# A change to a kernel

A Trainium2 kernel in raw Bass. Each change is traced through the code before it is run; then its result is given, and at the end why.

## The inputs

The reference program's inputs, by name, type and shape:

~~~text
x: float32 [4, 512, 512]
ctx_2048: float32 [4, 512, 512]
g_xattn: float32 [2]
g_ffn: float32 [2]
L0_xattn_Wi: float32 [1536, 16]
L0_xattn_bi: float32 [16]
L0_xattn_Wf: float32 [1536, 16]
L0_xattn_bf: float32 [16]
L0_xattn_ln_scale: float32 [512]
L0_ffn_gate_cp: float32 [8134]
L0_ffn_up_cp: float32 [8134]
L0_ffn_down_cp: float32 [8134]
L1_ffn_gate_w: float32 [2048, 512]
L1_ffn_up_w: float32 [2048, 512]
L1_ffn_down_w: float32 [512, 2048]
~~~

## The kernel

This version passes the check below. Parts that the changes do not touch are left out, as marked.

~~~python
from contextlib import ExitStack
import concourse.bass as bass
from concourse import mybir
import numpy as np
F32 = mybir.dt.float32
F16 = mybir.dt.float16
BF16 = mybir.dt.bfloat16
U32 = mybir.dt.uint32
U8 = mybir.dt.uint8
I32 = mybir.dt.int32
ALU = mybir.AluOpType
ACT = mybir.ActivationFunctionType
# ... lines 13 to 15 left out
P = 128
B, S, D = 4, 512, 512
# ... lines 18 to 22 left out
VW = DH + 1
INTER = 2048
KI = INTER // P
def scoped(nc, used):
    def sem(name):
        used.append(nc.alloc_semaphore(name))
        return used[-1]
    return sem
class Tally:
    def __init__(self, eng, sem, it, per):
        self.eng, self.sem, self.it, self.per, self.n = eng, sem, it, per, 0
    def inc(self, ins):
        self.n += 1
        ins.then_inc(self.sem, 1)
    def wait(self):
        self.eng.wait_ge(self.sem, self.it * self.per + self.n)
    def done(self):
        assert self.n == self.per, self.n
# ... lines 41 to 47 left out
    own = np.where(p // DH == c // VW, np.float32(DH ** -0.5), np.float32(0))
# ... lines 49 to 56 left out
PEAKS_FIRST = 11
PEAK_HEADS = {2: (0, 1, 4, 8, 13, 14, 15), 3: (1, 4, 8, 13, 14, 15)}
GROUPS = NH // HG
ROWS_G = P // B
def mlstm_phase(nc, A, X, tg, CST, idf, idb, idh, spline, peaks, ROOM, used, stack):
    def sb(name, shape, dt=F32):
        return stack.enter_context(nc.sbuf_tensor(name, shape, dt))
    def ps(name):
        return stack.enter_context(nc.psum_tensor(name, [P, 512], F32))
    sem = scoped(nc, used)
# ... lines 67 to 77 left out
    TM = sb("TM", [P, 17, B, NH])
# ... lines 79 to 93 left out
    EPS = sb("EPS", [P, 3])
    T = [ps("T0")]
# ... lines 96 to 107 left out
    def QT(b):
# ... lines 109 to 131 left out
    with nc.Block() as block:
        @block.sync
        def _(sp):
# ... lines 135 to 156 left out
            for b in range(B):
# ... lines 158 to 170 left out
                else:
                    done = PEAKS_FIRST + 2 + sum(len(PEAK_HEADS[i]) for i in range(2, b))
# ... lines 173 to 227 left out
        def _(act):
# ... lines 229 to 283 left out
            for b in range(B):
                for h in range(NH):
# ... lines 286 to 289 left out
                    for c in range(NC):
                        ins = nc.scalar.activation(DD[:, n % 4, c * P:(c + 1) * P], E[n % 2][:, c * P:(c + 1) * P], ACT.Exp,
                                                   bias=TM[:, 13 + c, b, h:h + 1])
# ... lines 293 to 308 left out
        def _(pe):
# ... lines 310 to 380 left out
            def weigh(n):
# ... lines 382 to 386 left out
                for c in range(NC):
                    at = (2 * c + jj) * VW
# ... lines 389 to 441 left out
        def _(v):
# ... lines 443 to 464 left out
            def own(ins):
                n_own[0] += 1
                ins.then_inc(dve_own, 1)
            def owned():
                v.wait_ge(dve_own, n_own[0])
# ... lines 470 to 643 left out
N_CTRL = int(D * INTER / 128.9)
RUNS = N_FLAT // P
RC = RUNS // P
SUB = 512
POLY = 4
# ... lines 649 to 657 left out
PIECES = 5
# ... lines 659 to 664 left out
ROWS_C = INTER // CLASSES
# ... lines 666 to 681 left out
ROW_ORDER = np.concatenate([c[0] for c in row_classes()])
# ... lines 683 to 693 left out
    for at, part in ((CT_HIGH, high), (CT_LOW, high), (CT_AGAIN, low)):
        out[at:at + PIECES * POLY] = part
    return out
def class_constants():
# ... lines 698 to 702 left out
    for c, (rows, knots, centre, regions, raw) in enumerate(row_classes()):
        at = slice(c * ROWS_C, (c + 1) * ROWS_C)
# ... lines 705 to 725 left out
    index = ROW_ORDER.reshape(INTER // P, P).T
# ... lines 727 to 731 left out
def class_windows(cps):
    _, i = spline_grid()
    base = i.reshape(INTER, D)[ROW_ORDER, 0]
    at = np.clip(base[:, None] - 1 + np.arange(2 * POLY)[None, :], 0, N_CTRL - 1)
# ... lines 736 to 744 left out
def spline_constants():
# ... lines 746 to 750 left out
    order = down_order()
# ... lines 752 to 761 left out
def windows(cp):
    _, i = spline_grid()
    base = i[np.arange(RUNS) * P][down_order()]
    at = np.clip(base[None, :] - 1 + np.arange(5)[:, None], 0, N_CTRL - 1)
    return np.ascontiguousarray(np.asarray(cp)[at].reshape(5, P, RC).transpose(1, 0, 2))
class SplineCoefficients:
    def __init__(self, nc, A, SCL, CO, scratch, stack):
        def sb(name, shape, dt=F32):
            return stack.enter_context(nc.sbuf_tensor(name, shape, dt))
        self.A, self.SCL, self.CO, self.scratch = A, SCL, CO, scratch
# ... lines 772 to 780 left out
        self.SC = sb("SC", [P, 3])
        self.loaded, self.mx_ready, self.all_max, self.parts_ready, self.parts_stored, self.own = (
            nc.alloc_semaphore("k_" + n) for n in ("loaded", "mx", "all_max", "parts", "parts_stored", "own"))
# ... lines 784 to 790 left out
    def store(self, sp):
# ... lines 792 to 799 left out
    def vector_steps(self, v):
        WIN, CPW, COEF, CCOEF, TMP, CF, CO, PB, MX, MXA, SC, SCL = (
            self.WIN, self.CPW, self.COEF, self.CCOEF, self.TMP, self.CF, self.CO, self.PB, self.MX, self.MXA, self.SC, self.SCL)
        own, parts_ready = Tally(v, self.own, 0, 0), self.parts_ready
        def step(ins):
            own.inc(ins)
            own.wait()
# ... lines 807 to 847 left out
CLASS_UNITS = 2 * INTER // SUB
# ... lines 849 to 857 left out
def spline_phase(nc, A, X, tg, CO, MV, RS, GW, W2, idf, scratch, natural, nat_stored, IDX, idx_loaded, features, quantiser, WF, used, stack):
    def sb(name, shape, dt=F32):
        return stack.enter_context(nc.sbuf_tensor(name, shape, dt))
    sem = nc.alloc_semaphore
# ... lines 862 to 871 left out
    EPS = sb("EPSW", [P, 1])
    PS = [stack.enter_context(nc.psum_tensor(f"SP{i}", [P, SUB], F32)) for i in range(6)]
    T = [stack.enter_context(nc.psum_tensor(f"ST{i}", [P, SUB], F32)) for i in range(2)]
# ... lines 875 to 881 left out
    def chunk(j):
# ... lines 883 to 893 left out
    with nc.Block() as block:
# ... lines 895 to 940 left out
        def _(act):
# ... lines 942 to 955 left out
            for u in range(UNITS_W):
# ... lines 957 to 975 left out
                if u == SCALE_UNIT:
                    act.wait_ge(mv_ready, TILES)
                    nc.scalar.activation(SD[:, 2 * NC:TILES], MV[:, 2 * NC:TILES, 1], ACT.Sqrt, bias=EPS[:, 0:1]).then_inc(sd_ready, 1)
# ... lines 979 to 1020 left out
        def _(v):
# ... lines 1022 to 1028 left out
            for j in range(CHUNKS):
                if j == 6:
                    features.low(v, 0, range(0, 2), T)
                if j == 2:
                    v.wait_ge(sd_ready, 1)
                    v.reciprocal(RS[:, 0:NC], SD[:, 0:NC]).then_inc(eps_ready, 1)
# ... lines 1035 to 1039 left out
                v.tensor_tensor(CT[CT_LOW:CT_LOW + n, t, cols], chunk(j)[0:n, :], CT[CT_HIGH:CT_HIGH + n, t, cols],
                                ALU.subtract).then_inc(ct_rest, 1)
# ... lines 1042 to 1045 left out
            for u in range(UNITS_W):
# ... lines 1047 to 1050 left out
                at = u % (INTER // SUB) if u < CLASS_UNITS else u - CLASS_UNITS
                mask = (MKC if u < CLASS_UNITS else MK)[:, :].bitcast(U8)[:, at * SUB:(at + 1) * SUB]
                v.copy_predicated(WF[0:rows(u), u % 4, :], mask, unit(u)[1][0:rows(u), :]).then_inc(wf_selected, 1)
                if u in STATS_UNITS:
                    n = STATS_UNITS.index(u) + NC
# ... lines 1056 to 1062 left out
                if u in NORM_UNITS:
                    half = NORM_UNITS.index(u)
                    if half == 0:
                        v.wait_ge(sd_ready, 2)
                        v.reciprocal(RS[:, NC:2 * NC], SD[:, NC:2 * NC]).then_inc(eps_ready, 1)
                        v.wait_ge(eps_ready, 3)
                    features.norm(v, 1, range(2 * half, 2 * half + 2))
                if u in TURN_UNITS:
                    features.low(v, 1, [TURN_UNITS.index(u)], T)
# ... lines 1072 to 1075 left out
                if u == SCALE_UNIT:
                    quantiser.scales(v)
            v.wait_ge(sd_ready, 3)
            v.reciprocal(RS[:, 2 * NC:TILES], SD[:, 2 * NC:TILES]).then_inc(eps_ready, 1)
            v.wait_ge(eps_ready, 4)
BLK = 32
QT = 1024
QTILES = D * INTER // (P * QT)
def rounded(v, own, src, val, mag, inv, nb):
    blocks = lambda a: a.rearrange("p (n k) -> p n k", k=BLK)
    wide = lambda a: a.unsqueeze(2).to_broadcast([P, nb, BLK])
    own.inc(v.tensor_tensor(blocks(val), blocks(src), wide(inv), ALU.mult))
    own.wait()
    yield
    own.inc(v.tensor_scalar(mag.bitcast(U32), val.bitcast(U32), 0x7F800000, None, ALU.bitwise_and))
    own.wait()
    own.inc(v.tensor_scalar(mag, mag, 2.0 ** -6, 1.5 * 2.0 ** 20, ALU.max, ALU.mult))
    own.wait()
    yield
    own.inc(v.tensor_tensor(val, val, mag, ALU.add))
    own.wait()
    own.inc(v.tensor_tensor(val, val, mag, ALU.subtract))
    own.wait()
def quantise(v, own, src, val, mag, inv, scale, nb):
    yield from rounded(v, own, src, val, mag, inv, nb)
    yield
    blocks = val.rearrange("p (n k) -> p n k", k=BLK)
    own.inc(v.tensor_tensor(blocks, blocks, scale.unsqueeze(2).to_broadcast([P, nb, BLK]), ALU.mult))
    own.wait()
def quantised_layout(ws):
    gate_up = [w.reshape(2, INTER // (2 * P), P, KD, P).transpose(3, 0, 2, 1, 4) for w in ws[:2]]
# ... lines 1107 to 1113 stand in the diff
    def __init__(self, nc, A, AM, MXA, stack):
        self.raw, self.AM, self.MXA = A["ffn1_weights"], AM, MXA
        self.VAL = stack.enter_context(nc.sbuf_tensor("VALP", [P, 2, QT], F32))
        self.MX = stack.enter_context(nc.sbuf_tensor("MXQ", [P, 3], F32))
        self.raw_loaded = [nc.alloc_semaphore(f"p_raw{i}") for i in range(2)]
        self.peak_ready, self.mx_ready, self.all_max = (nc.alloc_semaphore("p_" + n) for n in ("peak", "mx", "all_max"))
    def transfers(self, sp, first, last):
        for n in range(first, last):
            if n >= 2:
                sp.wait_ge(self.peak_ready, n - 1)
            sp.dma_start(self.VAL[:, n % 2, :], self.raw[n]).then_inc(self.raw_loaded[n % 2], 16)
    def peak(self, v, n):
        v.wait_ge(self.raw_loaded[n % 2], 16 * (n // 2 + 1))
        v.tensor_reduce(self.AM[:, n, :], self.VAL[:, n % 2, :].rearrange("p (m k) -> p m k", k=BLK), AX.X, ALU.max,
                        apply_absolute_value=True).then_inc(self.peak_ready, 1)
    def largest_here(self, v):
        v.wait_ge(self.peak_ready, Q_TILES)
        v.tensor_reduce(self.MX[:, :], self.AM[:, :, :].rearrange("p (t q) k -> p t (q k)", t=3), AX.X,
                        ALU.max).then_inc(self.mx_ready, 1)
    def largest(self, pool):
        pool.wait_ge(self.mx_ready, 1)
        pool.partition_all_reduce(self.MXA[:, :], self.MX[:, :], P, RMAX).then_inc(self.all_max, 1)
# ... lines 1136 to 1142 stand in the diff
        for i in range(STEPS):
            span = STEPS if s < STAGES - 1 else STEPS - 5
# ... lines 1145 to 1169 stand in the diff
        sp.dma_start(self.VAL[:, n % Q_SLOTS, :], self.raw[n]).then_inc(self.raw_loaded[n % Q_SLOTS], 16)
    def keep(self, sp, n):
        sp.wait_ge(self.ql_ready, n + 1)
        sp.dma_start(self.store[n].rearrange("a p c -> p a c"), self.Q[:, n % 2, :, :]).then_inc(self.stored[n % 2], 16)
    def kept(self, sp):
        for s in range(2):
            sp.wait_ge(self.stored[s], 16 * (Q_TILES // 2))
    def scales(self, v):
        n = [0]
        def step(ins):
            n[0] += 1
            ins.then_inc(self.scale_own, 1)
            v.wait_ge(self.scale_own, n[0])
        v.wait_ge(self.all_max, 1)
# ... lines 1184 to 1218 stand in the diff
        pool.tensor_tensor(blocks, blocks, self.AM[:, n, :].unsqueeze(2).to_broadcast([P, QT // BLK, BLK]),
                           ALU.mult).then_inc(self.val_ready, 1)
    def low(self, pool, n):
        pool.wait_ge(self.qh_ready, n + 1)
        pool.tensor_tensor(self.Q[:, n % 2, 1, :], self.VAL[:, n % Q_SLOTS, :], self.Q[:, n % 2, 0, :],
                           ALU.subtract).then_inc(self.ql_ready, 1)
    def high(self, act, n):
        act.wait_ge(self.val_ready, n + 1)
        if n >= 2:
            act.wait_ge(self.stored[n % 2], 16 * (n // 2))
        self.nc.scalar.copy(self.Q[:, n % 2, 0, :], self.VAL[:, n % Q_SLOTS, :]).then_inc(self.qh_ready, 1)
# ... lines 1230 to 1232 left out
class Features:
    def __init__(self, nc, A, X, MV, RS, idf, kept, WL, stack):
        def sb(name, shape, dt=F32):
            return stack.enter_context(nc.sbuf_tensor(name, shape, dt))
        self.nc, self.A, self.X, self.MV, self.RS, self.idf, self.kept_at = nc, A, X, MV, RS, idf, kept
# ... lines 1238 to 1249 left out
    def near(self, b, at):
        step = D // KD // CLASSES
        at += (b % 2) * FEATURE_ROWS
        return bass.AP(self.kept_at.tensor, at * 2 * S, [[2 * S, WIDTH], [S, 2], [step * 2 * S, CLASSES], [1, S]])
# ... lines 1254 to 1273 left out
    def norm(self, v, b, cs):
        for c in cs:
# ... lines 1276 to 1278 left out
            v.tensor_scalar(self.XN[:, c, :], self.X[:, n, :], self.MV[:, n, 0:1], self.RS[:, n:n + 1],
                            ALU.subtract, ALU.mult).then_inc(self.xn_ready, 1)
    def high(self, act, b, ks, T):
        for k in ks:
            act.wait_ge(self.t_ready, b * KD + k + 1)
            self.nc.scalar.activation(self.XQ[:, 0, k, :], T[k % 2][:, :], ACT.Copy, scale=XS).then_inc(self.xh_ready, 1)
    def low(self, v, b, ks, T):
        for k in ks:
            v.wait_ge(self.xh_ready, b * KD + k + 1)
            v.scalar_tensor_tensor(out=self.XQ[:, 1, k, :], in0=T[k % 2][:, :], scalar=XS, in1=self.XQ[:, 0, k, :],
                                   op0=ALU.mult, op1=ALU.subtract).then_inc(self.xl_ready, 1)
    def high_moments(self, act, b, ms, T):
        for m in ms:
            act.wait_ge(self.m_ready, b * 2 + m + 1)
            self.nc.scalar.activation(self.MQ[:, m, 0, :], T[m][:, :], ACT.Copy, scale=MS).then_inc(self.mh_ready, 1)
    def low_moments(self, v, b, ms, T):
        for m in ms:
            v.wait_ge(self.mh_ready, b * 2 + m + 1)
            v.scalar_tensor_tensor(out=self.MQ[:, m, 1, :], in0=T[m][:, :], scalar=MS, in1=self.MQ[:, m, 0, :],
                                   op0=ALU.mult, op1=ALU.subtract).then_inc(self.ml_ready, 1)
# ... lines 1299 to 1326 left out
class FirstBatch:
    def __init__(self, nc, X, tg, idf, WH, WL, ROOM, ctx_in, stack):
        def sb(name, shape, dt=F32):
            return stack.enter_context(nc.sbuf_tensor(name, shape, dt))
# ... lines 1331 to 1344 left out
        (self.st_ready, self.mv_ready, self.sd_ready, self.rs_ready, self.xn_ready, self.qh_ready, self.ql_ready, self.cm_ready,
         self.cm_all, self.cs_ready, self.kh_ready, self.kl_ready, self.vt_turned, self.vt_ready, self.own) = (
            nc.alloc_semaphore("e_" + n) for n in (
# ... lines 1348 to 1350 left out
    def step(self, v, ins):
        self.n_own += 1
        ins.then_inc(self.own, 1)
        v.wait_ge(self.own, self.n_own)
# ... lines 1355 to 1363 left out
    def deviation(self, act, b):
        act.wait_ge(self.mv_ready, (b + 1) * NC)
        cs = slice(b * NC, (b + 1) * NC)
        self.nc.scalar.activation(self.SD[:, cs], self.MV[:, cs, 1], ACT.Sqrt, bias=self.EPS[:, 0:1]).then_inc(self.sd_ready, 1)
    def inverse(self, v, b):
# ... lines 1369 to 1374 left out
    def queries(self, act):
        act.wait_ge(self.rs_ready, 1)
        for c in range(NC):
            self.nc.scalar.activation(self.XN[:, c, :], self.X[:, c, :], ACT.Identity, scale=self.RS[:, c:c + 1],
                                      bias=self.NB[:, c:c + 1]).then_inc(self.xn_ready, 1)
    def high(self, act):
        act.wait_ge(self.xn_ready, NC)
        self.nc.scalar.copy(self.Q2[:, 0, 0, :, :], self.XN[:, :, :]).then_inc(self.qh_ready, 1)
    def low(self, v):
        v.wait_ge(self.qh_ready, 1)
        v.tensor_tensor(self.Q2[:, 0, 1, :, :], self.XN[:, :, :], self.Q2[:, 0, 0, :, :], ALU.subtract).then_inc(self.ql_ready, 1)
# ... lines 1386 to 1402 left out
    def scale(self, v, bank):
# ... lines 1404 to 1410 left out
    def keys(self, act):
        act.wait_ge(self.cs_ready, 1)
        self.nc.scalar.activation(self.K2[:, 0, 0, :, :], self.CTX[:, :, :], ACT.Copy, scale=self.CM[:, 0, 4:5]).then_inc(self.kh_ready, 1)
    def keys_low(self, v):
        v.wait_ge(self.kh_ready, 1)
        v.scalar_tensor_tensor(out=self.K2[:, 0, 1, :, :], in0=self.CTX[:, :, :], scalar=self.CM[:, 0, 4:5],
                               in1=self.K2[:, 0, 0, :, :], op0=ALU.mult, op1=ALU.subtract).then_inc(self.kl_ready, 1)
# ... lines 1418 to 1424 left out
    def values(self, act, j, bank):
        act.wait_ge(self.vt_turned, j + 1)
        self.nc.scalar.activation(self.VT[:, j, :], bank[:, :], ACT.Copy, scale=self.tg[:, 1:2]).then_inc(self.vt_ready, 1)
ENTRY = {"deviation": 0, "inverse": 1, "queries": 2, "high": 4, "low": 5, "turn": (7, 9), "values": (8, 10),
         "top": 11, "columns": 12, "everywhere": 13, "keys": 14}
def turned_weights(sp, store, t, part, W, done, tiles=range(QTILES)):
    for q in tiles:
        sp.dma_start_transpose(out=W[:, t, q * QT:(q + 1) * QT].rearrange("p (j c) -> p j c", c=P),
                               in_=store[t * QTILES + q, part]).then_inc(done, 16)
def ffn0_phase(nc, A, X, tg, idh, GW, W2, natural, nat_stored, IDX, idx_loaded, features, SCL, quantiser, ROOM, ctx_in, entry, stack):
    def sb(name, shape, dt=F32):
        return stack.enter_context(nc.sbuf_tensor(name, shape, dt))
    sem = nc.alloc_semaphore
# ... lines 1438 to 1442 left out
    T, GU = ([stack.enter_context(nc.psum_tensor(f"F{n}{i}", [P, 512], F32)) for i in range(2)] for n in ("T", "G"))
    DN = [stack.enter_context(nc.psum_tensor(f"FD{i}", [P, 512], F32)) for i in range(NC)]
    w2_loaded = [sem(f"c_w2{i}") for i in range(2)]
    (g_ready, u_ready, sg_ready, hm_ready, hh_ready, hl_ready, dn_ready, x_added, ds_ready) = (sem("c_" + n) for n in (
# ... lines 1447 to 1449 left out
    def stage_tiles(s):
        return range(sum(STAGE_TILES[0:s]), sum(STAGE_TILES[0:s + 1]))
    with nc.Block() as block:
        @block.sync
        def _(sp):
            sp.wait_ge(nat_stored, 16 * (KI // 4))
            for n in range(Q_SLOTS):
                quantiser.load(sp, n)
            for s in range(STAGES):
                tiles = stage_tiles(s)
                for n in tiles:
                    if s == STAGES - 1 and n == tiles[1]:
                        sp.wait_ge(hl_ready, B * KI)
                        sp.dma_start(ROOM[:, :, :], A["ctx_2048"].rearrange("b (c p) d -> b p c d", p=P)[0]).then_inc(ctx_in[0], 16)
                    if n + Q_SLOTS < Q_TILES:
                        quantiser.load(sp, n + Q_SLOTS)
                    quantiser.keep(sp, n)
                    if s + 2 < B:
                        if n == tiles[0]:
                            features.keep_elements(sp, s + 2)
                        elif n == tiles[1]:
# ... lines 1471 to 1473 left out
                        elif n == tiles[2]:
                            features.near_moments(sp, s + 2)
            quantiser.kept(sp)
        @block.gpsimd
        def _(pool):
            def step(b, i):
                pool.wait_ge(hh_ready, b * KI + i + 1)
                pool.tensor_tensor(HL[:, KI - 1 - i, :], HM[:, i % 2, :], HH[:, i, :], ALU.subtract).then_inc(hl_ready, 1)
            pool.wait_ge(idx_loaded, 16)
            pool.wait_ge(nat_stored, 16 * (KI // 4))
            for i in range(KI):
                pool.indirect_dma_start(W2[:, i, :, :].rearrange("p a c -> p (a c)"), None, natural,
                                        bass.IndirectOffsetOnAxis(ap=IDX[:, i:i + 1], axis=0)).then_inc(w2_loaded[2 * i // KI], 16)
            for s in range(STAGES):
                for i in range(STEPS):
                    at = s * STEPS + i
                    for n in stage_tiles(s):
                        if ROUNDED_STEP[n] == at:
                            quantiser.scaled(pool, n)
                    for n in range(Q_TILES):
                        if ROUNDED_STEP[n] + 1 == at:
                            quantiser.low(pool, n)
                    if s + 1 < B:
                        step(s + 1, i)
        @block.scalar
        def _(act):
            def silu(b, i):
# ... lines 1501 to 1503 left out
                nc.scalar.activation(SG[:, i % 2, :], pair(b, i)[0][:, :], ACT.Silu, scale=DS[:, 0:1]).then_inc(sg_ready, 1)
# ... lines 1505 to 1513 left out
            for s in range(STAGES):
                for i in range(STEPS):
                    at = s * STEPS + i
                    if s + 2 < B:
                        if i == PREP_HOOKS[0] + 1:
                            features.high(act, s + 2, range(0, 2), T)
                        if i == PREP_HOOKS[1] + 1:
                            features.high(act, s + 2, range(2, 4), T)
# ... lines 1522 to 1527 stand in the diff
                        silu(s + 1, i)
                        high(s + 1, i)
                    else:
                        if i == ENTRY["deviation"]:
                            entry.deviation(act, 0)
                        if i == ENTRY["queries"]:
# ... lines 1534 to 1538 left out
                        if i in ENTRY["values"]:
                            for j in range(2):
                                entry.values(act, 2 * ENTRY["values"].index(i) + j, GU[j])
# ... lines 1542 to 1545 left out
        def _(pe):
            def gate_up(b, i):
                c = i // (ROWS_C // P)
                banks, before = pair(b, i), 3 if b == 0 else 1
                rows, cols = slice(0, NF), slice(i * P, (i + 1) * P)
                if b or i >= before:
                    pe.wait_ge(sg_ready, b * KI + i - before + 1)
                for t in range(2):
                    if t == 1 and (b or i >= before):
                        pe.wait_ge(hm_ready, b * KI + i - before + 1)
                    for n, (lhs, rhs) in enumerate(((0, 0), (0, 1), (1, 0))):
# ... lines 1557 to 1559 left out
            def down(b, c, i):
                for n, (lhs, at, part) in enumerate(((HH, i, 0), (HH, i, 1), (HL, KI - 1 - i, 0))):
                    last = pe.matmul(DN[c][:, :], lhs[:, at, c * P:(c + 1) * P], W2[:, i, part, :],
# ... lines 1563 to 1569 left out
            for s in range(STAGES):
                for i in range(STEPS):
                    at = s * STEPS + i
# ... lines 1573 to 1583 left out
                    else:
# ... lines 1585 to 1591 left out
                        if i in ENTRY["turn"]:
                            for j in range(2):
                                pe.wait_ge(hm_ready, B * KI)
                                entry.turn(pe, 2 * ENTRY["turn"].index(i) + j, GU[j])
# ... lines 1596 to 1608 left out
        def _(v):
            n_own = [0]
            def own(ins):
                n_own[0] += 1
                ins.then_inc(ds_ready, 1)
                v.wait_ge(ds_ready, n_own[0])
# ... lines 1615 to 1621 left out
            def low(i):
# ... lines 1623 to 1625 left out
                v.tensor_tensor(HL[:, KI - 1 - i, :], HM[:, i % 2, :], HH[:, i, :], ALU.subtract).then_inc(hl_ready, 1)
            def add(b, c):
                v.wait_ge(dn_ready, b * NC + c + 1)
                x = X[:, b * NC + c, :]
                v.scalar_tensor_tensor(out=x, in0=DN[c][:, :], scalar=DS[:, 2:3], in1=x,
                                       op0=ALU.mult, op1=ALU.add).then_inc(x_added, 1)
            own(v.tensor_scalar(DS[:, 0:1], SCL[:, 0:1], 2.0 ** -20, None, ALU.mult))
            own(v.reciprocal(DS[:, 1:2], SCL[:, 0:1]))
            own(v.tensor_scalar(DS[:, 1:2], DS[:, 1:2], 2.0 ** -26, None, ALU.mult))
# ... lines 1635 to 1641 stand in the diff
            low(KI - 1)
            for s in range(STAGES):
                for i in range(STEPS):
                    at = s * STEPS + i
                    if s + 2 < B:
                        if i < 2:
                            features.norm(v, s + 2, range(2 * i, 2 * i + 2))
                        if i == PREP_HOOKS[0] + 1:
                            features.low(v, s + 2, range(0, 2), T)
                        if i == PREP_HOOKS[1] + 1:
                            features.low(v, s + 2, range(2, 4), T)
# ... lines 1653 to 1659 stand in the diff
                    if s == STAGES - 1:
                        if i == ENTRY["inverse"]:
                            entry.inverse(v, 0)
                        if i == ENTRY["top"]:
                            entry.top(v)
                            entry.low(v)
# ... lines 1666 to 1668 left out
                        if i == STEPS - 2:
                            entry.inverse(v, 1)
                            entry.scale(v, GU[1])
                            entry.keys_low(v)
                    if s + 1 < B:
                        if i == STEPS - 1:
                            for c in range(NC):
                                add(s, c)
                        gated(s + 1, i)
                    elif i % 4 == 3:
                        add(s, i // 4)
# ... lines 1680 to 1684 left out
RING = 6
# ... lines 1686 to 1689 left out
class Normaliser:
    def __init__(self, nc, X, stack, banks):
        def sb(name, shape, dt=F32):
            return stack.enter_context(nc.sbuf_tensor(name, shape, dt))
# ... lines 1694 to 1701 left out
        (self.sum_ready, self.all_ready, self.r_ready, self.rep_taken, self.o_taken, self.x_added) = (
            nc.alloc_semaphore("d_" + n) for n in ("sum", "all", "r", "rep_taken", "o_taken", "x_added"))
    def spread(self, sp, g):
        sp.wait_ge(self.r_ready, g + 1)
        for q in range(2):
            if g:
                sp.wait_ge(self.rep_taken, 2 * g + q - 1)
            for par in range(2):
                row = 64 * q + 32 * par
                for at in range(AC * par, AC * (par + 1), 32):
                    sp.dma_start(self.RB[at:at + 32, q, :], self.R4[row:row + 32, :]).then_inc(self.rep_in[q], 16)
    def residual(self, pool, c):
        pool.wait_ge(self.rep_taken, c + 1)
        x = self.X[:, c, :]
        pool.tensor_tensor(x, x, self.OS[:, c % OUTS, :], ALU.add).then_inc(self.x_added, 1)
# ... lines 1717 to 1723 left out
    def inverse_sums(self, v, g):
# ... lines 1725 to 1728 left out
        v.reciprocal(self.R4[:, :], self.TB[:, :]).then_inc(self.r_ready, 1)
# ... lines 1730 to 1735 left out
class Tokens:
    def __init__(self, nc, X, idh, ROOM, stack):
        def sb(name, shape, dt=F32):
            return stack.enter_context(nc.sbuf_tensor(name, shape, dt))
# ... lines 1740 to 1755 left out
    def deviation(self, act, tt, at=0):
        act.wait_ge(self.mv_ready, tt + 1)
        self.nc.scalar.activation(self.SD[:, at:at + 1], self.MV[:, 2 * at + 1:2 * at + 2], ACT.Sqrt,
                                  bias=self.EPS[:, 0:1]).then_inc(self.sd_ready, 1)
# ... lines 1760 to 1772 left out
    def moments(self, v, tt, at=0):
        own = Tally(v, self.s_own, tt, S_OWN)
        own.inc(v.bn_stats(self.ST[:, :], self.X[:, ds(tt, 1), :]))
        own.wait()
        v.sem_inc(self.passed, 1)
        v.bn_aggr(self.MV[:, 2 * at:2 * at + 2], self.ST[:, :]).then_inc(self.mv_ready, 1)
        own.done()
    def prepare(self, v, tt, at=0):
        own = Tally(v, self.x_own, tt, X_OWN)
# ... lines 1782 to 1785 left out
        own.wait()
# ... lines 1787 to 1805 left out
def attention_phase(nc, A, X, tg, idf, store, WH1, WL1, norm, tokens, ctx_in, entry, stack):
    def sb(name, shape, dt=F32):
        return stack.enter_context(nc.sbuf_tensor(name, shape, dt))
    sem = nc.alloc_semaphore
# ... lines 1810 to 1820 left out
    NB = sb("NB2", [P, NC])
    EPS = tokens.EPS
    CM = entry.CM
# ... lines 1824 to 1827 left out
    MX = stack.enter_context(nc.psum_tensor("A_M", [P, 2, S], F32))
# ... lines 1829 to 1833 left out
    cm_ready, cm_all, cs_ready, kh_ready, kl_ready, qh_ready, ql_ready, vt_turned, vt_ready, rs_ready, sd_ready = (
# ... lines 1835 to 1847 left out
    with nc.Block() as block:
# ... lines 1849 to 1878 left out
        def _(pool):
# ... lines 1880 to 1882 left out
            def scale(b):
# ... lines 1884 to 1930 left out
        def _(act):
# ... lines 1932 to 1967 left out
            for k in range(STEPS_A):
# ... lines 1969 to 1971 left out
                if k >= RING:
                    act.wait_ge(o_ready, k - RING + 1)
                    done = k - RING if (k - RING) % NC else k - RING + 1
                    act.wait_ge(added, done - done // NC)
                nc.scalar.activation(PT[:, k % RING, :, :], SB[k % 2][:, :, :], ACT.Exp,
                                     scale=CM[:, g // 2, 5:6]).then_inc(p_ready, 1)
# ... lines 1978 to 2100 left out
        def _(v):
            n_own = [0]
            def own(ins):
                n_own[0] += 1
                ins.then_inc(own_sem, 1)
            def owned():
                v.wait_ge(own_sem, n_own[0])
# ... lines 2108 to 2127 left out
            def scale(b):
# ... lines 2129 to 2138 left out
            def inverse(b):
# ... lines 2140 to 2154 left out
            def slot(g, i):
# ... lines 2156 to 2158 left out
                at = 2 * (i // NC)
# ... lines 2160 to 2231 left out
def ffn1_phase(nc, A, X, tg, idh, store, WH, WL, SCL, orr, stored, norm, tokens, stack):
    def sb(name, shape, dt=F32):
        return stack.enter_context(nc.sbuf_tensor(name, shape, dt))
    sem = nc.alloc_semaphore
# ... lines 2236 to 2238 left out
    V, M = (norm.SS[:, i, :, :].rearrange("p a s -> p (a s)") for i in range(2))
# ... lines 2240 to 2250 left out
    T = [stack.enter_context(nc.psum_tensor(f"HT{i}", [P, 2, 4, P], F16)) for i in range(2)]
# ... lines 2252 to 2258 left out
    with nc.Block() as block:
# ... lines 2260 to 2346 left out
        def _(pe):
# ... lines 2348 to 2359 left out
            def turn_last(qs):
                pe.wait_ge(hl_ready, LAST + 1 + qs[0] // 2)
                for q in qs:
                    if q >= 2:
                        pe.wait_ge(ht_taken, q - 1)
                    for part in range(2):
                        for k in range(4):
                            at = q * 512 + k * P
# ... lines 2368 to 2421 left out
        def _(v):
            n_ds = [0]
            def step(ins):
                n_ds[0] += 1
                ins.then_inc(ds_ready, 1)
                v.wait_ge(ds_ready, n_ds[0])
# ... lines 2428 to 2464 left out
            def quant_last(tt):
                own = Tally(v, h_own, tt, 0)
                own.n = tt * H_OWN
                def step(ins):
                    own.inc(ins)
                    own.wait()
# ... lines 2471 to 2473 left out
                for h in range(2):
# ... lines 2475 to 2491 left out
                    blocks = hv.rearrange("p (n k) -> p n k", k=BLK)
# ... lines 2493 to 2507 left out
            def quant_first():
                n, taken = INTER // BLK // 2, [0]
                def step(ins):
                    taken[0] += 1
                    ins.then_inc(first_own, 1)
                    v.wait_ge(first_own, taken[0])
# ... lines 2514 to 2534 left out
                blocks = V[:, :].rearrange("p (n k) -> p n k", k=BLK)
# ... lines 2536 to 2544 left out
                v.sem_inc(h_own, H_OWN)
# ... lines 2546 to 2580 left out
            def add(tt):
                v.wait_ge(dn_ready, tt + 1)
                x = X[:, ds(tt, 1), :]
                v.scalar_tensor_tensor(out=x, in0=DN[:, :], scalar=RSC[:, 0:1], in1=x,
                                       op0=ALU.mult, op1=ALU.add).then_inc(x_added, 1)
# ... lines 2586 to 2632 left out
def build_program(nc, A, out):
    with ExitStack() as top:
# ... lines 2635 to 2638 left out
        SCL = top.enter_context(nc.sbuf_tensor("SCL", [P, 3], F32))
        SCQ = top.enter_context(nc.sbuf_tensor("SCQ", [P, 3], F32))
        AM = top.enter_context(nc.sbuf_tensor("AMQ", [P, Q_TILES, QT // BLK], F32))
        MXA = top.enter_context(nc.sbuf_tensor("MXAQ", [P, 3], F32))
        SCF = top.enter_context(nc.sbuf_tensor("SCFQ", [P, 3], F32))
        CO = top.enter_context(nc.sbuf_tensor("CO", [P, 2, INTER // P, PIECES * POLY], F32))
        store = nc.dram_tensor("quantised_weights", [Q_TILES, 2, P, QT], F16).ap()
# ... lines 2646 to 2652 left out
        with ExitStack() as stack:
            spline = SplineCoefficients(nc, A, SCL, CO, scratch, stack)
            peaks = WeightPeaks(nc, A, AM, MXA, stack)
            quantiser = WeightQuantiser(nc, SCQ, AM, MXA, SCF, peaks.all_max)
# ... lines 2657 to 2662 left out
        with ExitStack() as weights:
# ... lines 2664 to 2666 left out
            RS = weights.enter_context(nc.sbuf_tensor("RS0", [P, TILES], F32))
            nat_stored = nc.alloc_semaphore("nat_stored")
            IDX = weights.enter_context(nc.sbuf_tensor("IDX", [P, KI], I32))
            idx_loaded = nc.alloc_semaphore("idx_loaded")
            features = Features(nc, A, X, MV, RS, CST[:, 0:P], features_kept, WL, weights)
            with ExitStack() as stack:
# ... lines 2673 to 2679 stand in the diff
            norm = Normaliser(nc, X, weights, weights)
            tokens = Tokens(nc, X, IDH[:, :], ROOM, weights)
            with ExitStack() as stack:
                attention_phase(nc, A, X, TG, CST[:, 0:P], store, WH, WL, norm, tokens, ctx_in, entry, stack)
            with ExitStack() as stack:
                ffn1_phase(nc, A, X, TG, IDH[:, :], store, WH, WL, SCQ, orr, stored, norm, tokens, stack)
_INS = ["x", "ctx_2048", "g_xattn", "g_ffn", "L0_xattn_Wi", "L0_xattn_bi", "L0_xattn_Wf", "L0_xattn_bf",
# ... lines 2687 to 2704 left out
~~~

## The check

Each version is built for the chip and then run in the instruction-level simulator with its race detector on. The run must end, and the outputs must be finite and agree with the reference within bounds. A version can fail by a data race, a semaphore race, a deadlock, NaN or inf, wrong values, a read of memory that it has not written, or a refusal by the build. The simulator fills memory that was never written with NaN and refuses most reads of bytes that still belong to an earlier tile.

## Change 1, to the kernel above

~~~diff
--- before.py
+++ after.py
@@ -1107,7 +1107,6 @@
     down = [ws[2].reshape(KD, P, QTILES, 2, P).transpose(2, 1, 3, 0, 4)]
     return np.ascontiguousarray(np.concatenate([w.reshape(QTILES, P, QT) for w in gate_up + down]))
 Q_TILES = 3 * QTILES
-Q_OWN = 7
 Q_SLOTS = 3
 PEAKS_B = Q_TILES // (B - 1)
 class WeightPeaks:
@@ -1136,7 +1135,14 @@
 STAGES = B
 STEPS = KI
 STAGE_TILES = (7, 6, 6, 5)
-CHUNKS_Q = 5
+CHUNKS_Q = 4
+LEAST = 1.5 * 2.0 ** 14
+INVERSES = (0, 8)
+def rounding_order():
+    order = [("divide", 0), ("exponent", 0)]
+    for n in range(1, Q_TILES):
+        order += [("divide", n), ("add", n - 1), ("subtract", n - 1), ("exponent", n)]
+    return order + [("add", Q_TILES - 1), ("subtract", Q_TILES - 1)]
 def rounding_plan():
     chunk_step, done = [], 0
     for s, n in enumerate(STAGE_TILES):
@@ -1145,25 +1151,29 @@
             upto = done + min(n * CHUNKS_Q, -(-n * CHUNKS_Q * (i + 1) // span))
             chunk_step += [s * STEPS + i] * (upto - len(chunk_step))
         done += n * CHUNKS_Q
-    return chunk_step, [chunk_step[CHUNKS_Q * n + CHUNKS_Q - 1] for n in range(Q_TILES)]
+    at = {what: chunk_step[k] for k, what in enumerate(rounding_order())}
+    return chunk_step, [at["exponent", n] for n in range(Q_TILES)], [at["subtract", n] for n in range(Q_TILES)]
 PREP_HOOKS = (2, 4, 6)
-CHUNK_STEP, ROUNDED_STEP = rounding_plan()
+CHUNK_STEP, EXPONENT_STEP, ROUNDED_STEP = rounding_plan()
 class WeightQuantiser:
     def __init__(self, nc, SCQ, AM, MXA, SC, all_max):
         self.SCQ, self.AM, self.MXA, self.SC, self.all_max = SCQ, AM, MXA, SC, all_max
         self.scale_own = nc.alloc_semaphore("q_scale_own")
-    def place(self, nc, A, store, stack):
+    def place(self, nc, A, CO, store, stack):
         def sb(name, shape, dt=F32):
             return stack.enter_context(nc.sbuf_tensor(name, shape, dt))
         self.nc, self.raw, self.store = nc, A["ffn1_weights"], store
-        self.MAG, self.IV = sb("MAGQ", [P, QT]), sb("IVQ", [P, QT // BLK])
+        self.MAG, self.LEAST = sb("MAGQ", [P, QT]), sb("LEASTQ", [P, 1])
+        self.IV = CO[:, :, :, :].rearrange("p t n f -> p (t n f)")[:, 0:2 * QTILES * QT // BLK].rearrange(
+            "p (n k) -> p n k", k=QT // BLK)
         self.VAL = sb("VALQ", [P, Q_SLOTS, QT])
         self.Q = sb("QQ", [P, 2, 2, QT], F16)
         sem = nc.alloc_semaphore
         self.raw_loaded = [sem(f"q_raw{i}") for i in range(Q_SLOTS)]
         self.stored = [sem(f"q_stored{i}") for i in range(2)]
-        (self.rounded_ready, self.val_ready, self.qh_ready, self.ql_ready, self.own) = (sem("q_" + n) for n in (
-            "rounded", "val", "qh", "ql", "own"))
+        (self.inverse_ready, self.least_ready, self.exponent_ready, self.bound_ready, self.rounded_ready, self.val_ready, self.qh_ready,
+         self.ql_ready, self.own) = (sem("q_" + n) for n in (
+             "inverse", "least", "exponent", "bound", "rounded", "val", "qh", "ql", "own"))
     def load(self, sp, n):
         if n >= Q_SLOTS:
             sp.wait_ge(self.ql_ready, n - Q_SLOTS + 1)
@@ -1184,35 +1194,55 @@
         step(v.tensor_scalar(self.MXA[:, :], self.MXA[:, :], 1e-30, None, ALU.max))
         step(v.tensor_scalar(self.SCQ[:, :].bitcast(U32), self.MXA[:, :].bitcast(U32), 0x7F800000, None, ALU.bitwise_and))
         step(v.reciprocal(self.SC[:, :], self.SCQ[:, :]))
-        step(v.tensor_scalar(self.SC[:, :], self.SC[:, :], 8192.0, None, ALU.mult))
+        step(v.tensor_scalar(self.SC[:, :], self.SC[:, :], -8192.0, None, ALU.mult))
         step(v.tensor_scalar(self.AM[:, :, :], self.AM[:, :, :], 1.0 / 448.0, 1e-30, ALU.mult, ALU.max))
+    def inverses(self, v, t):
+        tiles = slice(t * QTILES, (t + 1) * QTILES)
+        if t == 2:
+            v.wait_ge(self.rounded_ready, QTILES)
+        v.reciprocal(self.IV[:, t % 2 * QTILES:(t % 2 + 1) * QTILES, :], self.AM[:, tiles, :]).then_inc(self.inverse_ready, 1)
+        v.wait_ge(self.inverse_ready, 2 * t + 1)
+        v.tensor_scalar(self.AM[:, tiles, :], self.AM[:, tiles, :], self.SC[:, t:t + 1], None, ALU.mult).then_inc(self.inverse_ready, 1)
     def rounding(self, v):
-        for n in range(Q_TILES):
-            own = Tally(v, self.own, n, Q_OWN)
-            val, am, t = self.VAL[:, n % Q_SLOTS, :], self.AM[:, n, :], n // QTILES
-            blocks = val.rearrange("p (n k) -> p n k", k=BLK)
-            mag = self.MAG[:, :]
+        done = [0]
+        def own(ins):
+            done[0] += 1
+            ins.then_inc(self.own, 1)
+        def owned():
+            v.wait_ge(self.own, done[0])
+        def divide(n):
+            blocks = self.VAL[:, n % Q_SLOTS, :].rearrange("p (n k) -> p n k", k=BLK)
             v.wait_ge(self.raw_loaded[n % Q_SLOTS], 16 * (n // Q_SLOTS + 1))
-            own.inc(v.reciprocal(self.IV[:, :], am))
-            own.wait()
-            own.inc(v.tensor_scalar(am, am, self.SC[:, t:t + 1], None, ALU.mult))
+            if n == 2 * QTILES:
+                self.inverses(v, 2)
+            v.wait_ge(self.inverse_ready, 2 * (n // QTILES) + 2)
+            own(v.tensor_tensor(blocks, blocks, self.IV[:, n % (2 * QTILES), :].unsqueeze(2).to_broadcast([P, QT // BLK, BLK]), ALU.mult))
+        def exponent(n):
+            owned()
+            if n:
+                v.wait_ge(self.rounded_ready, n)
+            v.tensor_scalar(self.MAG[:, :].bitcast(U32), self.VAL[:, n % Q_SLOTS, :].bitcast(U32), 0x7F800000, None,
+                            ALU.bitwise_and).then_inc(self.exponent_ready, 1)
+        def add(n):
+            val = self.VAL[:, n % Q_SLOTS, :]
+            v.wait_ge(self.bound_ready, n + 1)
+            own(v.scalar_tensor_tensor(out=val, in0=self.MAG[:, :], scalar=LEAST, in1=val, op0=ALU.add, op1=ALU.add))
+        def subtract(n):
+            val = self.VAL[:, n % Q_SLOTS, :]
+            owned()
+            v.scalar_tensor_tensor(out=val, in0=self.MAG[:, :], scalar=LEAST, in1=val, op0=ALU.add,
+                                   op1=ALU.subtract).then_inc(self.rounded_ready, 1)
+        v.memset(self.LEAST[:, :], -LEAST).then_inc(self.least_ready, 1)
+        chunk = {"divide": divide, "exponent": exponent, "add": add, "subtract": subtract}
+        for what, n in rounding_order():
             yield
-            own.inc(v.tensor_tensor(blocks, blocks, self.IV[:, :].unsqueeze(2).to_broadcast([P, QT // BLK, BLK]), ALU.mult))
-            own.wait()
-            yield
-            own.inc(v.tensor_scalar(mag.bitcast(U32), val.bitcast(U32), 0x7F800000, None, ALU.bitwise_and))
-            own.wait()
-            own.inc(v.tensor_scalar(mag, mag, 2.0 ** -6, 1.5 * 2.0 ** 20, ALU.max, ALU.mult))
-            own.wait()
-            yield
-            own.inc(v.tensor_tensor(val, val, mag, ALU.add))
-            own.wait()
-            yield
-            own.inc(v.tensor_tensor(val, val, mag, ALU.subtract))
-            own.wait()
-            v.sem_inc(self.rounded_ready, 1)
-            own.done()
-            yield
+            chunk[what](n)
+    def bound(self, act, n):
+        if n == 0:
+            act.wait_ge(self.least_ready, 1)
+        act.wait_ge(self.exponent_ready, n + 1)
+        self.nc.scalar.activation(self.MAG[:, :], self.MAG[:, :], ACT.Relu, scale=1.5 * 2.0 ** 20,
+                                  bias=self.LEAST[:, 0:1]).then_inc(self.bound_ready, 1)
     def scaled(self, pool, n):
         blocks = self.VAL[:, n % Q_SLOTS, :].rearrange("p (n k) -> p n k", k=BLK)
         pool.wait_ge(self.rounded_ready, n + 1)
@@ -1522,6 +1552,9 @@
                         if i == PREP_HOOKS[2] + 1:
                             features.high_moments(act, s + 2, range(2), T)
                     for n in range(Q_TILES):
+                        if EXPONENT_STEP[n] == at:
+                            quantiser.bound(act, n)
+                    for n in range(Q_TILES):
                         if ROUNDED_STEP[n] + 1 == at:
                             quantiser.high(act, n)
                     if s + 1 < B:
@@ -1635,7 +1668,10 @@
             own(v.tensor_scalar(DS[:, 2:3], SCL[:, 0:1], SCL[:, 1:2], SCL[:, 2:3], ALU.mult, ALU.mult))
             own(v.tensor_scalar(DS[:, 2:3], DS[:, 2:3], tg[:, 2:3], 2.0 ** -7, ALU.mult, ALU.mult))
             chunks = quantiser.rounding(v)
+            next(chunks)
             for i in range(KI):
+                if i in INVERSES:
+                    quantiser.inverses(v, INVERSES.index(i))
                 gated(0, i)
                 if i:
                     low(i - 1)
@@ -1653,7 +1689,7 @@
                         if i == PREP_HOOKS[2] + 1:
                             features.low_moments(v, s + 2, range(2), T)
                     for n in range(CHUNK_STEP.count(at)):
-                        next(chunks)
+                        next(chunks, None)
                     if s == STAGES - 2 and i == 4:
                         v.wait_ge(x_added, NC)
                         entry.statistics(v, 0)
@@ -2673,7 +2709,7 @@
                 spline_phase(nc, A, X, TG, CO, MV, RS, GW, W2, CST[:, 0:P], scratch, natural, nat_stored, IDX, idx_loaded, features,
                              quantiser, ROOM, used, stack)
             with ExitStack() as stack:
-                quantiser.place(nc, A, store, stack)
+                quantiser.place(nc, A, CO, store, stack)
                 ffn0_phase(nc, A, X, TG, IDH[:, :], GW, W2, natural, nat_stored, IDX, idx_loaded, features, SCL,
                            quantiser, ROOM, ctx_in, entry, stack)
         with ExitStack() as weights:
~~~

### Trace

1. The diff in order.
- `Q_OWN` goes. `CHUNKS_Q` becomes 4; `LEAST`, `INVERSES` and `rounding_order()` arrive, and the plan also returns `EXPONENT_STEP`.
- `place` takes `CO`: `IV` becomes a view of it, `IVQ` goes, `LEASTQ` [P,1] arrives, and so do semaphores inverse, least, exponent and bound.
- `scales` uses -8192.
- `inverses` is new; `rounding` is rewritten as interleaved chunks; `bound` puts one step on ScalarE.
- The ScalarE loop calls `bound`; the VectorE prelude calls `next(chunks)` and `inverses`; the stage loop uses `next(chunks, None)`; `build_program` passes `CO`.

2. Counts. `QTILES` = 512·2048/(128·1024) = 8, so `Q_TILES` = 24. `rounding_order()` has 2 + 4·23 + 2 = 96 entries. `STAGE_TILES` sums to 24, times 4 = 96 steps. The prelude `next(chunks)` runs the memset and stops at the first `yield`; each later `next` runs one chunk, and the 96th ends the generator, which the default `None` absorbs. All 96 chunks run.

3. Chunk indices for n ≥ 1: divide 4n-2, exponent 4n+1, add 4n+3, subtract 4n+4 (the last add and subtract are 94 and 95). Stage 0 places ceil(28(i+1)/16): divide 0 and exponent 0 at step 0, divide 1 and add 0 at step 1. Never more than two chunks share a step, since the densest rate is 20/11 in the last stage. The last chunk is at step 48+10 = 58, so `ROUNDED_STEP + 1` = 59 lies inside 64 steps.

4. Does `IV` fit in `CO`, and who else uses those bytes? `CO` is [P, 2, 16, 20], 640 values; the slice takes 2·8·1024/32 = 512, viewed as 16×32. In the printed lines `CO` goes only to `SplineCoefficients` and `spline_phase`, whose block precedes this one. First writes under the new name are `inverses(v, 0)` for slots 0–7 and `inverses(v, 1)` for 8–15, and divide reads `n % 16` after `wait_ge(self.inverse_ready, 2 * (n // QTILES) + 2)`. Bytes are written before being read.

5. `inverses` by hand. t=0: the reciprocal increments to 1, `wait_ge(..., 1)`, then `AM` is scaled in place, reaching 2. t=1: waits for 3, which needs both earlier increments and its own reciprocal. t=2 is called from `divide(16)`: it first waits `rounded_ready` ≥ 8, so divides 0–7 have finished reading slots 0–7 before they are overwritten. By then subtract 14 has been issued, so 15 is reachable. It reaches 5, then 6, and divide waits 6. No wait can be met by a different set of increments. The in-place write of `AM` covers only tiles of t; GpSimd reads `AM[:, n]` after `rounded_ready` n+1, which follows divide n's wait on the scaled `AM`.

6. Same-engine hazards. The Trainium skill's VectorE page says the drain does not make a same-engine read-after-write safe, so each needs a wait. Exponent n reads `VAL` written by divide n: `owned()` waits for every divide and add issued. Subtract n reads `VAL` written by add n: `owned()` again, and the count also includes divide n+1. Add n reads `VAL` from divide n, covered by exponent's `owned()`. The divide of tile n+1 touches another slot of three.

7. `MAG` is a single buffer on two engines. Could exponent n overwrite it while add or subtract n-1 still reads? `v.wait_ge(self.rounded_ready, n)` requires subtract n-1 complete, and subtract waited for add n-1. ScalarE rewrites it after `exponent_ready` n+1; add waits `bound_ready` n+1. Subtract follows add. Each of the 24 rounds is a closed chain.

8. Values. `bound` gives relu(1.5·2^20·e − 1.5·2^14). The ScalarE page says scale and bias are one fused multiply-add. With e a power of two up to 2^8 the result 1.5·2^14·(2^14−1) is exact, and `op0=ALU.add` with `LEAST` restores max(1.5·2^20·e, 1.5·2^14). That equals the old `max(mag, 2^-6) * 1.5·2^20`. Subtract now computes (MAG+LEAST) − val, the negated rounding; `SC` is negated as well and multiplies `AM`, so `scaled` gives the old sign. `SCF` has no other printed reader. The `LEAST` bias is memset in the prelude and ScalarE waits `least_ready` once. Operands are fp32 in SBUF, the immediate and the [P,1] bias legal.

9. Can ScalarE and VectorE lock? At step `at` ScalarE runs `features.high`, then `bound(n)`, then `quantiser.high`, then silu. VectorE runs `features.low`, chunks, then `gated`. `bound(n)` sits in the step that issues exponent n, before the silu that `gated` needs. Add n has index two later, thus a same-or-later step. At step 1, add 0 waits on `bound(0)`, queued at step 0. No cycle.

10. Can a divide wait for raw data for ever? `load(n+3)` needs `low(n)`, in step `ROUNDED_STEP[n]+1`. Divide n+3 has index 4n+10, six after subtract n, hence about three steps later. Sync-queue order matters too: stage 0's `load(4)` sits behind `keep_elements`; divide 4 is chunk 14, at step 8, whereas the low features are issued by step 5. Divide 5 is chunk 18, step 10; low moments come at step 7. The exact waits inside the feature calls are left out. In the last stage `load(23)` sits behind `hl_ready` ≥ 64, all issued in stage 2, and divide 23 is chunk 90. Divide 21 is chunk 82, step 51, while `low(18)` runs at step 49. `high(n)` waits on `keep(n-2)`: `high(3)` at step 10 lies after step 7. The printed lines give progress.

11. Could step 10's "behind" order hurt at a stage boundary? Subtract 6 is chunk 28, step 16, so `low(6)` runs at 17 and `keep(6)` follows. Stage 1's `keep(7)` awaits `low(7)` at step 20, and `keep(9)` `low(9)` at about 25. Features for the next batch are needed near the end of that stage or later, so slack remains.

12. Space and names. `IVQ` frees 128 bytes, `LEASTQ` takes 4. Four semaphores are added; the total cannot be formed from the printed lines. No printed line still uses `Q_OWN`. Inside methods `LEAST` is the global and `self.LEAST` the tile.

13. Forecast: the riskiest new access is the rewrite of the shared `MAG` at exponent n, closed by `v.wait_ge(self.rounded_ready, n)`; the reuse of `IV` slots 0–7 is closed by `v.wait_ge(self.rounded_ready, QTILES)`. The remaining doubt is a hang through unseen feature waits on the sync queue. A pass is expected.

Verdict before the run: it passes the check (chance of passing: 84 in 100).

### Result

The version deadlocked.

~~~text
DeadlockException: Deadlock detected!
simulate(): machine quiescent with 29 timeline(s) still parked — deadlock:
  core 0 I-3911: parked on SemWait { wait: SyncWait { sync_type: semaphore, id: 125, ant_name: Some("q_ql"), wait_mode: sem_ge_imm, wait_value: Some(7), wait_reg: None }, receive_overhead_ns: 0 }
  core 0 I-4103: parked on SemWait { wait: SyncWait { sync_type: semaphore, id: 124, ant_name: Some("q_qh"), wait_mode: sem_ge_imm, wait_value: Some(7), wait_reg: None }, receive_overhead_ns: 35 }
  core 0 I-4442: parked on SemWait { wait: SyncWait { sync_type: semaphore, id: 123, ant_name: Some("q_val"), wait_mode: sem_ge_imm, wait_value: Some(7), wait_reg: None }, receive_overhead_ns: 4 }
[cut]
~~~

## Trying a fix

Likely by wait value and name, `load(9)` or `keep(6)` waits for `q_ql` 7, `low(6)` for `q_qh` 7 and `high(6)` for `q_val` 7. So the queue that runs `scaled` has passed to `low(6)` without issuing `scaled(6)`. It tests `ROUNDED_STEP[n] == at` only for `stage_tiles(s)`. `rounding_order()` puts subtract 6 at index 28, but stage 0 takes indices 0 to 27, so `ROUNDED_STEP[6]` is 16, in stage 1, whose tiles are 7 to 12. Subtracts 12 and 18, indices 52 and 76, slip to steps 32 and 48 alike. The interleaved order set this off. The repair must issue `scaled` for all 24 tiles; widening the scan matches the `low` and `high` loops and keeps the new order.

~~~diff
--- before.py
+++ after.py
@@ -1518,5 +1518,5 @@
                 for i in range(STEPS):
                     at = s * STEPS + i
-                    for n in stage_tiles(s):
+                    for n in range(Q_TILES):
                         if ROUNDED_STEP[n] == at:
                             quantiser.scaled(pool, n)
~~~

Each tile has one `ROUNDED_STEP`, so scanning `range(Q_TILES)` issues `scaled` exactly once per tile, in tile order and one step before its `low` and `high`. Tiles 6, 12 and 18 then come at steps 16, 32 and 48. No space or semaphore is added. The run stopped at tile 6, so a later fault could be hidden: the `IV` reuse at tile 16, the last stage's loads, or a left-out feature wait. The recounted steps leave slack. Chance of passing: 88 in 100.

The patched version passed the check.

The run confirms that the missing `scaled` calls caused the deadlock and that the `IV` reuse and the last stage's loads hold in the simulator; the patched version was not run on a chip. The patch cures the fault: it adds the three missing calls and gives up no part of the change. Of the first try's two choices for `q_ql`, the parked one is `load(9)`, which stands ahead of `keep(6)`. The same line covers tiles 12 and 18.

## Why change 1 failed

A wait can be met only if the increments it counts are in the program and none of them stands behind that wait, so every loop that emits work from a plan must scan every item that the plan can place in its range of steps. The old plan took each tile's own last chunk, which always fell inside that tile's stage; that alone made the scan over the stage's tiles safe. A chip would hang too: `scaled(6)` is not in the program, and the next increment of `val_ready`, from `scaled(7)`, stands behind `low(6)` on the same queue, while `low(6)` waits for `high(6)`, which waits for that count. The Trainium skill's page on debugging hangs lists unsatisfiable semaphore waits as a cause.

The trace in hindsight. Step 11 went wrong at the exact spot. It put subtract 6 at "chunk 28, step 16" and went straight to "`low(6)` runs at 17 and `keep(6)` follows", without testing tile 6 against `for n in stage_tiles(s):`. Step 3 likewise checked that `ROUNDED_STEP + 1` stays below 64, but not which loops consume `ROUNDED_STEP`. Reading that unchanged loop beside the new plan shows the skip before any run.

Step 10's "The printed lines give progress" is false for the failing version, and its `low(18)` at step 49 could never complete there. Step 9's "index two later" fails for tile 23, where exponent and add are 93 and 94; that one is harmless. Step 11's "`low(7)` at step 20" is off by one: subtract 7 is index 32, which stage 1 places at step 18, so `low(7)` is planned for step 19; that is harmless too. Step 10's "all issued in stage 2" holds only for the last 16 of the 64 increments of `hl_ready`; the others are issued earlier, so that is harmless as well. The doubt in step 13 named a hang, but through feature waits.

To carry over. When a software pipeline shifts an item's last stage past a boundary, run the boundary item through every unchanged loop that consumes the plan, checking that each loop's range still includes it at its new step.
